# A change to a kernel

A Trainium2 kernel in Tile for eight cores. Each change is traced through the code before it is run; then its result is given, and at the end why.

## The reference

~~~python
import numpy as np
import jax
import jax.numpy as jnp
def _softmax(x, axis=-1):
    return jax.nn.softmax(x, axis=axis)
def _gelu(x):
    return jax.nn.gelu(x, approximate=True)
def _silu(x):
    return jax.nn.silu(x)
def _sigmoid(x):
    return jax.nn.sigmoid(x)
def _layernorm(x, axis=-1, eps=1e-05):
    m = jnp.mean(x, axis=axis, keepdims=True)
    v = jnp.var(x, axis=axis, keepdims=True)
    return (x - m) / jnp.sqrt(v + eps)
def _scatter_add(tgt, idx, src, axis=0):
    return tgt.at[idx].add(src)
def _segment_sum(src, seg, n):
    return jax.ops.segment_sum(src, seg, n)
kernel_name = 'mk_sandwich_d1_jaxref_r8_29403e'
def setup_float32(seed: int=0):
    np.random.seed(seed)
    _w = jnp.asarray
    def _L0_attn_setup():
        import jax, jax.numpy as jnp
        import numpy as np
        import math
        B, L, D, H = (32, 64, 512, 32)
        HD = D // H
        key = jax.random.key(0)
        ks = jax.random.split(key, 9)
        s = 1.0 / math.sqrt(D)
        return {'x': jax.random.normal(ks[0], (B, L, D), jnp.float32), 'Wq': jax.random.normal(ks[1], (D, D), jnp.float32) * s, 'bq': jax.random.normal(ks[2], (D,), jnp.float32) * s, 'Wk': jax.random.normal(ks[3], (D, D), jnp.float32) * s, 'bk': jax.random.normal(ks[4], (D,), jnp.float32) * s, 'Wv': jax.random.normal(ks[5], (D, D), jnp.float32) * s, 'bv': jax.random.normal(ks[6], (D,), jnp.float32) * s, 'Wo': jax.random.normal(ks[7], (D, D), jnp.float32) * s, 'bo': jax.random.normal(ks[8], (D,), jnp.float32) * s}
    _L0_attn_in = _L0_attn_setup()
    def _L0_ffn_setup():
        import jax, jax.numpy as jnp
        import numpy as np
        THRESH_FACTOR = 0.7
        def _bitlinear(x, w, scale):
            w_abs = jnp.abs(w)
            thr = jnp.mean(w_abs) * THRESH_FACTOR
            wq = jnp.sign(w) * (w_abs > thr).astype(w.dtype)
            w_scaled = wq * scale
            return jnp.einsum('bsd,od->bso', x, w_scaled)
        key = jax.random.key(0)
        k1, k2, k3, k4 = jax.random.split(key, 4)
        dim, hidden = (512, 2048)
        x = jax.random.normal(k1, (2, 256, dim), dtype=jnp.float32)
        gate_w = jax.random.normal(k2, (hidden, dim), dtype=jnp.float32) / np.sqrt(dim)
        up_w = jax.random.normal(k3, (hidden, dim), dtype=jnp.float32) / np.sqrt(dim)
        down_w = jax.random.normal(k4, (dim, hidden), dtype=jnp.float32) / np.sqrt(hidden)
        return {'x': x, 'gate_w': gate_w, 'gate_scale': jnp.ones((hidden, 1), jnp.float32), 'up_w': up_w, 'up_scale': jnp.ones((hidden, 1), jnp.float32), 'down_w': down_w, 'down_scale': jnp.ones((dim, 1), jnp.float32)}
    _L0_ffn_in = _L0_ffn_setup()
    _d = {'L0_attn_x': _L0_attn_in['x'], 'L0_attn_Wq': _L0_attn_in['Wq'], 'L0_attn_bq': _L0_attn_in['bq'], 'L0_attn_Wk': _L0_attn_in['Wk'], 'L0_attn_bk': _L0_attn_in['bk'], 'L0_attn_Wv': _L0_attn_in['Wv'], 'L0_attn_bv': _L0_attn_in['bv'], 'L0_attn_Wo': _L0_attn_in['Wo'], 'L0_attn_bo': _L0_attn_in['bo'], 'L0_ffn_gate_w': _L0_ffn_in['gate_w'], 'L0_ffn_gate_scale': _L0_ffn_in['gate_scale'], 'L0_ffn_up_w': _L0_ffn_in['up_w'], 'L0_ffn_up_scale': _L0_ffn_in['up_scale'], 'L0_ffn_down_w': _L0_ffn_in['down_w'], 'L0_ffn_down_scale': _L0_ffn_in['down_scale']}
    _x0 = _d['L0_attn_x']
    _d['L0_attn_x'] = jax.random.normal(jax.random.fold_in(jax.random.key(0), 1), (2, 512, 512), dtype=_x0.dtype)
    del _x0
    return _d
def reference_float32(L0_attn_x, L0_attn_Wq, L0_attn_bq, L0_attn_Wk, L0_attn_bk, L0_attn_Wv, L0_attn_bv, L0_attn_Wo, L0_attn_bo, L0_ffn_gate_w, L0_ffn_gate_scale, L0_ffn_up_w, L0_ffn_up_scale, L0_ffn_down_w, L0_ffn_down_scale):
    def _L0_attn_ref(x, Wq, bq, Wk, bk, Wv, bv, Wo, bo):
        import jax, jax.numpy as jnp
        import numpy as np
        import math
        B, L, D, H = (32, 64, 512, 32)
        HD = D // H
        b, l, d = x.shape
        h, hd = (H, HD)
        q = (x @ Wq.T + bq).reshape(b, l, h, hd).transpose(0, 2, 1, 3)
        k = (x @ Wk.T + bk).reshape(b, l, h, hd).transpose(0, 2, 1, 3)
        v = (x @ Wv.T + bv).reshape(b, l, h, hd).transpose(0, 2, 1, 3)
        scores = jnp.einsum('bhqd,bhkd->bhqk', q, k) / math.sqrt(hd)
        causal = jnp.tril(jnp.ones((l, l), bool))
        scores = jnp.where(causal, scores, -jnp.inf)
        att = jax.nn.softmax(scores, axis=-1)
        out = jnp.einsum('bhqk,bhkd->bhqd', att, v)
        out = out.transpose(0, 2, 1, 3).reshape(b, l, d)
        return out @ Wo.T + bo
    def _L0_ffn_ref(x, gate_w, gate_scale, up_w, up_scale, down_w, down_scale):
        import jax, jax.numpy as jnp
        import numpy as np
        THRESH_FACTOR = 0.7
        def _bitlinear(x, w, scale):
            w_abs = jnp.abs(w)
            thr = jnp.mean(w_abs) * THRESH_FACTOR
            wq = jnp.sign(w) * (w_abs > thr).astype(w.dtype)
            w_scaled = wq * scale
            return jnp.einsum('bsd,od->bso', x, w_scaled)
        gate = _bitlinear(x, gate_w, gate_scale)
        up = _bitlinear(x, up_w, up_scale)
        hidden = jax.nn.silu(gate) * up
        out = _bitlinear(hidden, down_w, down_scale)
        return out
    x = L0_attn_x
    x = x + _layernorm(_L0_attn_ref(_layernorm(x, axis=-1), L0_attn_Wq, L0_attn_bq, L0_attn_Wk, L0_attn_bk, L0_attn_Wv, L0_attn_bv, L0_attn_Wo, L0_attn_bo), axis=-1)
    x = x + _layernorm(_L0_ffn_ref(_layernorm(x, axis=-1), L0_ffn_gate_w, L0_ffn_gate_scale, L0_ffn_up_w, L0_ffn_up_scale, L0_ffn_down_w, L0_ffn_down_scale), axis=-1)
    return x
_drawn_inputs = setup_float32
def setup_float32(seed=0):
    import zlib
    import numpy as np
    out = dict(_drawn_inputs(seed))
    spreads = {'L0_ffn_gate_scale': (1.0, 0.2),
     'L0_ffn_up_scale': (1.0, 0.2),
     'L0_ffn_down_scale': (1.0, 0.2)}
    factors = {}
    for name, (base, spread) in spreads.items():
        noise = np.random.default_rng([zlib.crc32(name.encode()), seed]).standard_normal(out[name].shape)
        drawn = base * np.exp(spread * noise) if base else spread * noise
        out[name] = jnp.asarray(drawn.astype(out[name].dtype))
    for name, factor in factors.items():
        out[name] = (out[name] * factor).astype(out[name].dtype)
    return out
def setup_inputs():
    return {k: jnp.asarray(v).astype(jnp.bfloat16) for k, v in setup_float32(0).items()}
def reference(**inputs):
    out = reference_float32(**{k: v.astype(jnp.float32) for k, v in inputs.items()})
    return jax.tree.map(lambda v: v.astype(jnp.bfloat16), out)
~~~

## The kernel

This version passes the check below. Parts that the changes do not touch are left out, as marked.

~~~python
import concourse.bass as bass
from concourse import mybir
from concourse.replica_groups import CoreAddress, get_dma_mask_from_physical, logical_to_physical_core_id
BF = mybir.dt.bfloat16
F32 = mybir.dt.float32
I32 = mybir.dt.int32
ET = mybir.EngineType
ALU = mybir.AluOpType
ACTF = mybir.ActivationFunctionType
AX = mybir.AxisListType
RG = [list(range(8))]
ALL = ("core_a", "core_b", "hbm")
HG = ("core_b", "hbm")
BIG = -1.0e30
SAFE = 75.0
def input_shard_spec():
    return {
        "L0_attn_x": (None, ALL, None),
        "L0_attn_Wq": (HG, None), "L0_attn_bq": (HG,),
        "L0_attn_Wk": (HG, None), "L0_attn_bk": (HG,),
        "L0_attn_Wv": (HG, None), "L0_attn_bv": (HG,),
        "L0_attn_Wo": (ALL, None),
        "L0_ffn_gate_w": (ALL, None),
        "L0_ffn_up_w": (ALL, None), "L0_ffn_up_scale": (ALL, None),
        "L0_ffn_down_w": (None, ALL),
    }
def kernel(tc, ins, outs):
    nc = tc.nc
    out = outs[0]
    V, A, T, G, S = nc.vector, nc.scalar, nc.tensor, nc.gpsimd, nc.sync
    with (
# ... lines 32 to 34 left out
        tc.psum_pool(name="ps_s", bufs=2) as ps_s,
        tc.psum_pool(name="ps_o", bufs=1) as ps_o,
        tc.psum_pool(name="ps_m", bufs=2) as ps_m,
    ):
        man = tc.manual_schedule(engines={ET.Pool, ET.SP, ET.PE, ET.Activation, ET.DVE})
        man.__enter__()
        x = sb.tile([128, 512], BF, name="x")
        S.dma_start(out=x[:], in_=ins["L0_attn_x"].rearrange("b t d -> (b t) d"))
        A.preload_act_table_set("natural_log_exp_and_others")
        wqkv = sb.tile([128, 3, 512], BF, name="wqkv")
        for i, n in enumerate(("Wk", "Wq", "Wv")):
            S.dma_start(out=wqkv[:, i, :], in_=ins["L0_attn_" + n][:, :])
        gw = sb.tile([128, 2, 512], BF, name="gw")
        S.dma_start(out=gw[:], in_=ins["L0_ffn_gate_w"].rearrange("(t p) d -> p t d", p=128))
        uw = sb.tile([128, 2, 512], BF, name="uw")
        S.dma_start(out=uw[:], in_=ins["L0_ffn_up_w"].rearrange("(t p) d -> p t d", p=128))
        dw = sb.tile([128, 4, 256], BF, name="dw")
        S.dma_start(out=dw[:], in_=ins["L0_ffn_down_w"].rearrange("(t p) d -> p t d", p=128))
        vecs = cp.tile([128, 1], BF, name="vecs")
        with nc.allow_non_contiguous_dma("small vector"):
            S.dma_start(out=vecs[:, 0:1], in_=ins["L0_attn_bq"].rearrange("(p o) -> p o", o=1))
        bvr = cp.tile([1, 4, 128], BF, name="bvr")
        S.dma_start(out=bvr[:], in_=ins["L0_attn_bv"].rearrange("(o r d) -> o r d", o=1, r=1).broadcast_to([1, 4, 128]))
        wo = sb.tile([64, 512], BF, name="wo")
        S.dma_start(out=wo[:], in_=ins["L0_attn_Wo"][:, :])
        gsr = cp.tile([16, 128], BF, name="gsr")
        S.dma_start(out=gsr[:], in_=ins["L0_ffn_gate_scale"].rearrange("(r p) o -> r (p o)", p=128))
        usb = cp.tile([128, 2], BF, name="usb")
        with nc.allow_non_contiguous_dma("small vector"):
            S.dma_start(out=usb[:], in_=ins["L0_ffn_up_scale"].rearrange("(t p) o -> p (t o)", p=128))
        scd = cp.tile([128, 512], BF, name="scd")
        S.dma_start(out=scd[:], in_=ins["L0_ffn_down_scale"].rearrange("h o -> (o h)").partition_broadcast(128))
        bor = cp.tile([1, 512], BF, name="bor")
        S.dma_start(out=bor[:], in_=ins["L0_attn_bo"].rearrange("(o d) -> o d", o=1))
        xh = []
        for h in range(2):
            t = sb.tile([128, 256], BF, name="xh%d" % h)
# ... lines 72 to 75 left out
        idn = cp.tile([128, 128], BF, name="idn")
        G.memset(idn[:], 1.0)
        G.affine_select(out=idn[:], in_=idn[:], compare_op=ALU.is_equal, fill=0.0, base=0,
                        pattern=[[-1, 128]], channel_multiplier=1)
        maskq = cp.tile([128, 128], BF, name="maskq")
# ... lines 81 to 83 left out
        maskk = cp.tile([128, 128], BF, name="maskk")
# ... lines 85 to 87 left out
        fold = cp.tile([128, 128], F32, name="fold")
        epst = cp.tile([128, 1], F32, name="epst")
        V.memset(epst[:], 1e-5)
        zero = cp.tile([128, 1], F32, name="zero")
        V.memset(zero[:], 0.0)
        onef = cp.tile([64, 128], F32, name="onef")
        G.memset(onef[:], 1.0)
        nhalf = cp.tile([128, 1], F32, name="nhalf")
        V.memset(nhalf[:], -0.5)
        onesf = cp.tile([128, 128], F32, name="onesf")
        V.memset(onesf[:], 1.0 / (2048 * 512))
        ones = cp.tile([128, 128], BF, name="ones")
        V.memset(ones[:], 1.0)
        sl = sb.tile([128, 2, 2, 256], BF, name="sl")
        V.memset(sl[:], 0.0)
        dpat = cp.tile([128, 2, 32], BF, name="dpat")
        V.memset(dpat[:], 0.0)
        for a in range(2):
            V.memset(dpat[:, a, 16 * a:16 * a + 16], 1.0)
        vz = sb.tile([128, 4, 4, 2, 32], BF, name="vz")
        V.memset(vz[:], 0.0)
        xg = sb.tile([128, 4, 8, 64], BF, name="xg")
        ms_all = sb.tile([128, 8, 3], F32, name="ms_all")
        og = [sb.tile([128, 8, 32], BF, name="og%d" % h) for h in range(2)]
        wgu = [[sb.tile([128, 8, 4, 128], BF, name="wgu%d%d" % (t, g)) for g in range(2)] for t in range(2)]
        wdn = [sb.tile([128, 8, 512], BF, name="wdn%d" % t) for t in range(2)]
        wot = sb.tile([128, 8, 4, 64], BF, name="wot")
        fin = [sb.tile([128, 8, 256], BF, name="fin%d" % h) for h in range(2)]
# ... lines 116 to 120 left out
        def gather(dst, src):
            n = dst
            nd = len(src.shape) - 1
            ax = " ".join("abc"[:nd])
            s = sem.pop()
            if nd > 1:
                dst = dst.rearrange("p r %s -> p r (%s)" % (ax, ax))
                src = src.rearrange("p %s -> p (%s)" % (ax, ax))
            cc.remote_dma_broadcast_einops(dst, src, remote_sem=s, repeat="R p f -> S p R f")
            cc.wait_inc(s, 16, acquire=[n])
        dm = cp.tile([128, 2, 8, 64], BF, name="dm")
# ... lines 132 to 137 left out
        def residual_moments():
            for h in range(2):
                m = sb.tile([128, 1], F32, name="mvx%d" % h)
                for b in range(2):
                    for d in range(2):
                        r = 64 * d + 32 * b
                        G.tensor_copy(out=m[r:r + 32, :], in_=mv1[64 * b + 32 * h:64 * b + 32 * h + 32, 0:1])
                mvx.append(m)
        def residual(h):
            c = sb.tile([128, 256], F32, name="xc%d" % h)
            G.tensor_scalar(out=c[:], in0=xh[h][:], scalar1=mvx[h][:], scalar2=None, op0=ALU.subtract)
            xc.append(c)
        def stats(src, nm):
            st = wk.tile([src.shape[0], 6], F32, name=nm + "st")
            V.bn_stats(out=st[:], in_=src)
            mv = sb.tile([src.shape[0], 2], F32, name=nm + "mv")
            V.bn_aggr(out=mv[:], in_=st[:])
            return mv
        mv = stats(x[:], "l1")
        pm = cp.tile([128, 2], F32, name="pm")
        V.reduce_sum(out=pm[:], in_=idn[:].rearrange("p (j a d) -> p a j d", j=4, a=2), axis=AX.XY)
        pmq = cp.tile([128, 2], F32, name="pmq")
        V.tensor_scalar(out=pmq[:], in0=pm[:], scalar1=0.25, scalar2=None, op0=ALU.mult)
        hself = cp.tile([128, 8], F32, name="hself")
        V.reduce_sum(out=hself[:], in_=idn[:].rearrange("p (h d) -> p h d", h=8), axis=AX.X)
        hsel = cp.tile([128, 8], BF, name="hsel")
        V.tensor_copy(out=hsel[:], in_=hself[:])
        for d in range(2):
            G.tensor_tensor(out=fold[:, 64 * d:64 * d + 64], in0=idn[:, 0:64], in1=idn[:, 64:128], op=ALU.add)
        lnv = wk.tile([128, 1], F32, name="lnv")
        A.activation(out=lnv[:], in_=mv[:, 1:2], func=ACTF.Ln, bias=epst[:])
        rs1 = wk.tile([128, 1], F32, name="rs1")
        A.activation(out=rs1[:], in_=lnv[:], func=ACTF.Exp, scale=-0.5)
        xn = sb.tile([128, 512], BF, name="xn")
        V.tensor_scalar(out=xn[:], in0=x[:], scalar1=mv[:, 0:1], scalar2=rs1[:], op0=ALU.subtract, op1=ALU.mult)
        wT = sb.tile([128, 3, 4, 128], BF, name="wT")
        def w_transpose(i, cpy):
            tq = ps_m.tile([128, 4, 128], BF, name="tq", tag="m")
            for k in range(4):
                T.transpose(tq[:, k, :], wqkv[:, i, 128 * k:128 * k + 128], idn[:])
            cpy(out=wT[:, i, :, :], in_=tq[:])
        def warm(n, w=512):
            wm = ps_m.tile([128, 512], F32, name="wm", tag="m")
            for _ in range(n):
                T.matmul(wm[:, 0:w], lhsT=idn[:], rhs=wT[:, 0].rearrange("p k c -> p (k c)")[:, 0:w],
                         start=True, stop=True)
        w_transpose(0, A.copy)
        xnt = sb.tile([128, 8, 4, 64], BF, name="xnt")
        tps = [ps_s.tile([128, 3 if i == 0 else 1, 128], BF, name="tp%d" % i, tag="s") for i in range(2)]
        for k in range(4):
            T.transpose(tps[k // 3][:, k % 3, :], xn[:, 128 * k:128 * k + 128], idn[:])
        for b in range(2):
            for i, (cpy, k0, k1) in enumerate(((V.tensor_copy, 0, 3), (A.copy, 3, 4))):
# ... lines 191 to 197 left out
        msum = sb.tile([128, 3], F32, name="msum")
        for i, w in enumerate((gw, uw)):
            junk = wk.tile([128, 1024], BF, name="junk")
            A.activation(out=junk[:], in_=w[:].rearrange("p a b -> p (a b)"), func=ACTF.Abs,
                         accum_out=msum[:, i:i + 1])
        V.tensor_reduce(out=msum[:, 2:3], in_=dw[:].rearrange("p a b -> p (a b)"), axis=AX.X, op=ALU.add,
                        apply_absolute_value=True)
        gather(ms_all[:], msum[:])
        w_transpose(1, A.copy)
        w_transpose(2, V.tensor_copy)
        raw = [sb.tile([128, 2, 4, 128], BF, name="raw%d" % t) for t in range(3)]
        def raw_gu(t, cpy):
            tr = ps_s.tile([128, 2, 4, 128], BF, name="tr", tag="s")
            for g, w in enumerate((gw, uw)):
                for k in range(4):
                    T.transpose(tr[:, g, k, :], w[:, t, 128 * k:128 * k + 128], idn[:])
            cpy(out=raw[t][:], in_=tr[:])
        raw_gu(0, V.tensor_copy)
        raw_gu(1, V.tensor_copy)
        wot_s = sb.tile([128, 4, 64], BF, name="wot_s")
        tw = ps_m.tile([128, 4, 64], BF, name="tw", tag="m")
        for k in range(4):
            T.transpose(tw[:, k, :], wo[:, 128 * k:128 * k + 128], idn[0:64, 0:64])
        A.copy(out=wot_s[:], in_=tw[:])
        trd = ps_o.tile([128, 2, 4, 128], BF, name="trd", tag="po1")
        for t in range(2):
            for d in range(4):
                T.transpose(trd[:, t, d, :], dw[:, d, 128 * t:128 * t + 128], idn[:])
        A.copy(out=raw[2][:], in_=trd[:])
        gather(wot[:], wot_s[:])
        residual(0)
        bqf = cp.tile([128, 1], F32, name="bqf")
        V.tensor_copy(out=bqf[:], in_=vecs[:])
        bqm = cp.tile([128, 1], F32, name="bqm")
        V.tensor_tensor(out=bqm[:], in0=bqf[:], in1=pmq[:, 1:2], op=ALU.mult)
        usf = cp.tile([128, 2], F32, name="usf")
        V.tensor_copy(out=usf[:], in_=usb[:])
        pms = ps_s.tile([128, 24], F32, name="pms", tag="s")
        T.matmul(pms[:], lhsT=onesf[:], rhs=ms_all[:].rearrange("p r c -> p (r c)"), start=True, stop=True)
        tg = ps_m.tile([128, 16], BF, name="tg", tag="m")
        T.transpose(tg[:], gsr[:], idn[0:16, 0:16])
        gsc = cp.tile([128, 16], F32, name="gsc")
        A.copy(out=gsc[:], in_=tg[:])
        mean = sb.tile([128, 3], F32, name="mean")
        V.reduce_sum(out=mean[:], in_=pms[:].rearrange("p (r c) -> p c r", r=8), axis=AX.X)
        thr = sb.tile([128, 2, 3], F32, name="thr")
# ... lines 244 to 246 left out
        def ternary_ops(t, i):
            dst = sb.tile([128, 512], BF, name="tern%d%d" % (t, i))
            src = (raw[t][:, i] if i < 2 else raw[2][:, t]).rearrange("p k c -> p (k c)")
            gt = sb.tile([128, 512], BF, name="gt%d%d" % (t, i))
            lt = sb.tile([128, 512], BF, name="lt%d%d" % (t, i))
# ... lines 252 to 265 left out
        qz = sb.tile([128, 2, 512], BF, name="qz")
        kT = sb.tile([128, 512], BF, name="kT")
        sq = sb.tile([128, 2, 512], BF, name="sq")
        sk = sb.tile([128, 512], BF, name="sk")
        pk = [ps_o.tile([128, 256], F32, name="pk%d" % i, tag="po%d" % i) for i in range(2)]
        pq = [ps_m.tile([128, 256], F32, name="pq%d" % i, tag="m") for i in range(2)]
        def k_proj(i):
            for k in range(4):
                T.matmul(pk[i][:], lhsT=wT[:, 0, k, :], rhs=xg[:, k, 4 * i:4 * i + 4, :].rearrange("p r t -> p (r t)"),
                         start=(k == 0), stop=(k == 3))
        def q_proj(i):
            for k in range(4):
                T.matmul(pq[i][:], lhsT=wT[:, 1, k, :],
                         rhs=xg[:, k, :, 32 * i:32 * i + 32], start=(k == 0), stop=(k == 3))
        def q_evac(i, a):
            V.tensor_scalar(out=qz[:, a, 256 * i:256 * i + 256], in0=pq[i][:], scalar1=bqf[:],
                            scalar2=pmq[:, a:a + 1], op0=ALU.add, op1=ALU.mult)
        q_proj(0)
        k_proj(0)
        k_proj(1)
        q_evac(0, 0)
        A.copy(out=kT[:, 0:256], in_=pk[0][:])
        A.activation(out=qz[:, 1, 0:256], in_=pq[0][:], func=ACTF.Identity, scale=pmq[:, 1:2], bias=bqm[:])
        ops00[1]()
        ops00[2]()
        gather(wgu[0][0][:].rearrange("p r k c -> p r (k c)"), w_c00[:])
        V.tensor_copy(out=kT[:, 256:512], in_=pk[1][:])
        G.tensor_tensor(out=sk[:], in0=kT[:], in1=kT[:], op=ALU.mult)
        def segs(u):
            if u < 2:
                return [(u, 0, 0), (u, 1, 256)]
            return [(a, kb, 256 * a + 128 * (kb - 2)) for a in range(2) for kb in (2, 3)]
        po = [None, None]
        units = [(h, jp, u) for h in range(2) for jp in range(2) for u in range(3)]
        sps, pts = {}, {}
        def s_unit(i):
            h, jp, u = units[i]
            ps = ps_s.tile([128, 2, 512], F32, name="ps", tag="s")
            for (a, kb, o) in segs(u):
                n = 256 - 64 * kb
                for jj in range(2):
                    g = slice(32 * (2 * jp + jj), 32 * (2 * jp + jj) + 32)
                    T.matmul(ps[:, jj, o:o + n], lhsT=kT[g, 128 * kb:128 * kb + 128],
                             rhs=qz[g, a, 256 * h + 64 * kb:256 * h + 256], start=True, stop=True,
                             tile_position=(g.start, 0))
            sps[i] = ps
        def e_unit(i):
            h, jp, u = units[i]
            ps = sps.pop(i)
            pt = wk.tile([128, 2, 512], BF, name="pt", bufs=8)
            if u < 2:
                A.activation(out=pt[:, :, 0:448], in_=ps[:, :, 0:448], func=ACTF.Exp)
            else:
                A.activation(out=pt[:].rearrange("p j (g c) -> p j g c", c=256)[:, :, :, 0:192],
                             in_=ps[:].rearrange("p j (g c) -> p j g c", c=256)[:, :, :, 0:192], func=ACTF.Exp)
            pts[i] = pt
        def d_unit(i):
            h, jp, u = units[i]
            pt = pts[i]
            if u < 2:
                blk = pt[:].rearrange("p j (g c) -> p (j g) c", c=256)[:, :, 0:64]
            else:
                blk = pt[:].rearrange("p j (g c) -> p (j g) c", c=128)[:, :, 0:64]
            (G if u < 2 else V).tensor_tensor(out=blk, in0=blk, in1=dm[:, h, 0:blk.shape[1], :], op=ALU.mult)
        def pv_unit(i):
            h, jp, u = units[i]
            pt = pts.pop(i)
            if jp == 0 and u == 0:
                po[h] = ps_o.tile([128, 2, 256], F32, name="po%d" % h)
                if h == 1:
                    T.matmul(po[h][:].rearrange("p a q -> p (a q)"), lhsT=idn[:],
                             rhs=sl[:, h].rearrange("p a q -> p (a q)"), start=True, stop=False,
                             skip_group_check=True)
            for (a, kb, o) in segs(u):
                n = 256 - 64 * kb
                for jj in range(2):
                    last = (u == 2 and a == 1 and kb == 3)
                    first = (i == 0 and kb == 0)
                    c0 = 64 * jp + 32 * jj
                    c1 = 64 * (1 - jp) + 32 * jj
                    T.matmul(po[h][c0:c0 + 32, 0, 64 * kb:256], lhsT=vz[:, kb, 2 * jp + jj, a, :],
                             rhs=pt[:, jj, o:o + n], start=first, stop=last, tile_position=(0, c0),
                             skip_group_check=True)
                    T.matmul(po[h][c1:c1 + 32, 1, 64 * kb:256], lhsT=dpat[:, a, :],
                             rhs=pt[:, jj, o:o + n], start=first, stop=last, tile_position=(0, c1),
                             skip_group_check=True)
            if i == 0:
                for jj in range(2):
                    for r, z in ((64 + 32 * jj, 0), (32 * jj, 1)):
                        T.matmul(po[0][r:r + 32, z, :], lhsT=sl[:, 0, 0, 0:32], rhs=sl[:, 0, 1, :], start=True,
                                 stop=False, tile_position=(0, r), skip_group_check=True)
        recs, ots = [None, None], [None, None]
        def recips(h):
            lnd = wk.tile([128, 256], F32, name="lnd")
            A.activation(out=lnd[:], in_=po[h][:, 1, :], func=ACTF.Ln)
            recs[h] = wk.tile([128, 256], F32, name="rec")
            A.activation(out=recs[h][:], in_=lnd[:], func=ACTF.Exp, scale=-1.0)
            ots[h] = sb.tile([128, 256], BF, name="ot%d" % h)
        def quotients(h, i):
            r0, r1 = 64 * i, 64 * (1 - i)
            V.tensor_tensor(out=ots[h][r0:r0 + 64, :], in0=po[h][r0:r0 + 64, 0, :], in1=recs[h][r1:r1 + 64, :],
                            op=ALU.mult)
        def send(h):
            s = sem.pop()
            cc.remote_dma_broadcast_einops(og[h][:], ots[h][:].rearrange("p (s t) -> p s t", s=8), remote_sem=s,
                                           rearrange="R p S f -> S p R f")
            cc.wait_inc(s, 16, acquire=[og[h][:]])
        def proj_mm(h, ks, pp=None):
            if pp is None:
                pp = ps_o.tile([128, 512], F32, name="pp%d" % h, tag="po%d" % h)
            for k in ks:
                for d in range(2):
                    for b in range(2):
                        r = 64 * d + 32 * b
                        if k < 0:
                            lhsT, rhs = ones[0:1, 0:32], bor[:, 256 * d:256 * d + 256]
                        else:
                            lhsT, rhs = og[h][:, 4 * b + k, :], wot[:, 4 * d:4 * d + 4, k, :]
                        T.matmul(pp[r:r + 32, 0:256], lhsT=lhsT, rhs=rhs, start=(k < 0), stop=(k == 3),
                                 tile_position=(0, r), skip_group_check=True)
            return pp
        def rsqrt(out_, in_, act, scale=1.0):
            if act:
                l = wk.tile([128, 64], F32, name="lnr")[:, 0:in_.shape[1]]
                A.activation(out=l, in_=in_, func=ACTF.Ln, bias=epst[:], scale=scale)
                A.activation(out=out_, in_=l, func=ACTF.Exp, scale=-0.5)
                return
            v = wk.tile([128, 1], F32, name="veps")
            V.tensor_scalar(out=v[:], in0=in_, scalar1=scale, scalar2=1e-5, op0=ALU.mult, op1=ALU.add)
            G.tensor_tensor(out=out_, in0=v[:], in1=nhalf[:], op=ALU.pow)
        def moments(pp, nm):
            st = sb.tile([128, 2, 6], F32, name=nm + "st")
            V.bn_stats(out=st[:, 0, :], in_=pp[:, 0:256])
            for i in range(2):
                V.tensor_copy(out=st[64 * i:64 * i + 64, 1, :], in_=st[64 - 64 * i:128 - 64 * i, 0, :])
            mm = sb.tile([128, 2], F32, name=nm + "mm")
            V.bn_aggr(out=mm[:], in_=st[:])
            return mm
        class Norm:
            def __init__(self, h, act):
                self.h, self.act = h, act
            def moments(self):
                self.mm = moments(pp[self.h], "l2%d" % self.h)
            def scale2(self):
                self.rs2 = sb.tile([128, 1], F32, name="rs2%d" % self.h)
                rsqrt(self.rs2[:], self.mm[:, 1:2], self.act)
            def centre(self):
                h = self.h
                self.pc = sb.tile([128, 256], F32, name="pc%d" % h)
                V.tensor_scalar(out=self.pc[:], in0=pp[h][:, 0:256], scalar1=self.mm[:, 0:1], scalar2=None,
                                op0=ALU.subtract)
            def x1(self, out_, res):
                V.scalar_tensor_tensor(out=out_, in0=self.pc[:], scalar=self.rs2[:], in1=res, op0=ALU.mult,
                                       op1=ALU.add)
            def raw(self):
                h = self.h
                self.xr = sb.tile([128, 256], BF, name="xr%d" % h)
                self.x1(self.xr[:], xc[h][:])
            def square(self):
                h = self.h
                self.ssq = sb.tile([128, 1], F32, name="ssq%d" % h)
                junk = wk.tile([128, 256], BF, name="sqj")
                A.activation(out=junk[:], in_=self.xr[:], func=ACTF.Square, accum_out=self.ssq[:])
            def row_act(self):
                h = self.h
                xsq = sb.tile([128, 4, 64], BF, name="xsq%d" % h)
                A.activation(out=xsq[:], in_=self.xT[:], func=ACTF.Square)
                sm = pp[h][:, 256:320]
                for k in range(4):
                    T.matmul(sm, lhsT=ones[:], rhs=xsq[:, k, :], start=(k == 0), stop=(k == 3), skip_group_check=True)
                self.bcs = sb.tile([128, 64], F32, name="bcs%d" % h)
                rsqrt(self.bcs[:], sm, True, 1.0 / 512)
            def scale3(self):
                h = self.h
                sm = pp[h][:, 320:321]
                T.matmul(sm, lhsT=fold[:], rhs=self.ssq[:], start=True, stop=True, skip_group_check=True)
                self.rs3 = sb.tile([128, 1], F32, name="rs3%d" % h)
                rsqrt(self.rs3[:], sm, self.act, 1.0 / 512)
            def transpose(self):
                h = self.h
                self.t2 = ps_m.tile([128, 2, 128], BF, name="t2", tag="m")
                for k in range(2):
                    T.transpose(self.t2[:, k, :], self.xr[:, 128 * k:128 * k + 128], idn[:])
            def spread(self):
                h = self.h
                self.xT = sb.tile([128, 4, 64], BF, name="xT%d" % h)
                V.tensor_copy(out=self.xT[:].rearrange("p (d k) t -> p d k t", d=2),
                              in_=self.t2[:].rearrange("p k (d t) -> p d k t", d=2))
            def diagonal(self):
                h = self.h
                self.dg = sb.tile([64, 64], F32, name="dg%d" % h)
                V.tensor_scalar(out=self.dg[:], in0=idn[0:64, 0:64], scalar1=self.rs3[0:64, :], scalar2=None,
                                op0=ALU.mult)
            def row(self):
                h = self.h
                bc = pp[h][:, 256:320]
                T.matmul(bc, lhsT=onef[:], rhs=self.dg[:], start=True, stop=True, skip_group_check=True)
                self.bcs = sb.tile([128, 64], F32, name="bcs%d" % h)
                V.tensor_copy(out=self.bcs[:], in_=bc)
            def scaled(self):
                h = self.h
                self.xTs = sb.tile([128, 4, 64], BF, name="xTs%d" % h)
                V.tensor_tensor(out=self.xTs[:], in0=self.xT[:],
                                in1=self.bcs[:].unsqueeze(1).broadcast_to([128, 4, 64]), op=ALU.mult)
            def wide(self):
                x1w = sb.tile([128, 256], F32, name="x1w%d" % self.h)
                self.x1(x1w[:], xh[self.h][:])
                return x1w
        hid = [sb.tile([128, 16, 64], BF, name="hid%d" % h) for h in range(2)]
        SLOT = ("ssmss", "msmss")
        SUB = ((0, 4), (4, 4), (8, 4), (12, 2), (14, 2))
        def up_mm(h, xT, u, between=lambda: None):
            m0, n = SUB[u]
            tag = SLOT[h][u]
            pg = (ps_m if tag == "m" else ps_s).tile([128, 2, 256], F32, name="pg", tag=tag)
# ... lines 481 to 484 left out
                        T.matmul(pg[:, g, 64 * i:64 * i + 64], lhsT=wgu[t][g][:, r, k, :],
                                 rhs=xT[:, k, :], start=(k == 0), stop=(k == 3))
                if g == 0:
                    between()
            return pg
        def up_raw(h, pg, bcs, u=0):
            m0 = SUB[u][0]
            bc = bcs[:].unsqueeze(1).broadcast_to([128, 4, 64])
            gu = [wk.tile([128, 4, 64], F32, name="gu%d" % g) for g in range(2)]
            for g in range(2):
                V.tensor_tensor(out=gu[g][:], in0=pg[:, g, :].rearrange("p (i t) -> p i t", i=4), in1=bc, op=ALU.mult)
            sg = wk.tile([128, 4, 64], F32, name="sgr")
            for i in range(4):
                m = 2 * ((m0 + i) % 8) + (m0 + i) // 8
                A.activation(out=sg[:, i, :], in_=gu[0][:, i, :], func=ACTF.Silu, scale=gsc[:, m:m + 1])
            G.tensor_tensor(out=hid[h][:, m0:m0 + 4, :], in0=gu[1][:], in1=sg[:], op=ALU.mult)
        def up_act(h, pg, u):
            m0, n = SUB[u]
            sg = wk.tile([128, 256], F32, name="sg")
            for i in range(n):
                m = 2 * ((m0 + i) % 8) + (m0 + i) // 8
                A.activation(out=sg[:, 64 * i:64 * i + 64], in_=pg[:, 0, 64 * i:64 * i + 64], func=ACTF.Silu,
                             scale=gsc[:, m:m + 1])
            V.tensor_tensor(out=hid[h][:, m0:m0 + n, :].rearrange("p a b -> p (a b)"),
                            in0=pg[:, 1, 0:64 * n], in1=sg[:, 0:64 * n], op=ALU.mult)
        def down_mm(h):
            pd = ps_m.tile([128, 512], F32, name="pd", tag="m")
            for m in range(16):
                for d in range(2):
                    T.matmul(pd[64 * d:64 * d + 64, 0:256], lhsT=hid[h][:, m, :],
                             rhs=wdn[m // 8][:, m % 8, 256 * d:256 * d + 256],
                             start=(m == 0), stop=(m == 15), tile_position=(0, 64 * d), skip_group_check=True)
            return pd
        def finish(h, pd, x1w, mm, rs):
            y = wk.tile([128, 256], F32, name="y")
            V.tensor_scalar(out=y[:], in0=pd[:, 0:256], scalar1=mm[:, 0:1], scalar2=None, op0=ALU.subtract)
            yo = sb.tile([128, 256], BF, name="yo%d" % h)
            V.scalar_tensor_tensor(out=yo[:], in0=y[:], scalar=rs[:], in1=x1w[:], op0=ALU.mult, op1=ALU.add)
            return yo
        def store(h, eng):
            for d in range(2):
                for b in range(2):
                    eng.dma_start(
                        out=out[b].rearrange("(r h t) (e f) -> e h t r f", h=2, t=32, e=2)[d, h],
                        in_=fin[h][64 * d + 32 * b:64 * d + 32 * b + 32, :, :])
        s_unit(0)
        e_unit(0)
        V.tensor_tensor(out=sq[:, :, 0:256], in0=qz[:, :, 0:256], in1=qz[:, :, 0:256], op=ALU.mult)
        q_proj(1)
        s_unit(1)
        e_unit(1)
        pv = ps_o.tile([128, 4, 128], F32, name="pv", tag="po0")
        T.matmul(pv[:].rearrange("p t c -> p (t c)"), lhsT=ones[0:1, :], rhs=bvr[:].rearrange("p r d -> p (r d)"),
                 start=True, stop=False, skip_group_check=True)
        def v_proj(t):
            for k in range(4):
                T.matmul(pv[:, t, :], lhsT=xg[:, k, 2 * t:2 * t + 2, :].rearrange("p r t -> p (r t)"),
                         rhs=wT[:, 2, k, :], start=False, stop=(k == 3), skip_group_check=True)
        def v_evac(a):
            V.tensor_copy(out=vz[:, :, :, a, 16 * a:16 * a + 16],
                          in_=pv[:].rearrange("p t (j a d) -> p t j a d", j=4, a=2)[:, :, :, a, :])
        pn = ps_o.tile([128, 2, 4, 8], F32, name="pn", tag="po1")
        def q_norms(ts):
            for t in ts:
                for a in range(2):
                    T.matmul(pn[:, 0, t, :], lhsT=sq[:, a, 128 * t:128 * t + 128], rhs=hsel[:], start=(a == 0),
                             stop=(a == 1))
        todo = []
        dst = {}
        for (t, i) in ((0, 1), (1, 0), (1, 1), (0, 2), (1, 2)):
            w, ops = ternary_ops(t, i)
            out_ = (wgu[t][i][:].rearrange("p r k c -> p r (k c)") if i < 2 else wdn[t][:])
            dst[(t, i)] = (out_, w[:])
            todo += ops
        def dve(n):
            for _ in range(min(n, len(todo))):
                todo.pop(0)()
        d_unit(0)
        for a in range(2):
            q_evac(1, a)
        V.tensor_tensor(out=sq[:, :, 256:512], in0=qz[:, :, 256:512], in1=qz[:, :, 256:512], op=ALU.mult)
        v_proj(0)
        s_unit(2)
        e_unit(2)
        d_unit(1)
        v_proj(1)
        s_unit(3)
        e_unit(3)
        dve(2)
        q_norms((0, 1))
        for t in range(4):
            T.matmul(pn[:, 1, t, :], lhsT=sk[:, 128 * t:128 * t + 128], rhs=hsel[:], start=True, stop=True)
        q_norms((2, 3))
        nmx = sb.tile([128, 2], BF, name="nmx")
        V.tensor_reduce(out=nmx[:], in_=pn[:].rearrange("p i t h -> p i (t h)"), axis=AX.X, op=ALU.max)
        v_proj(2)
        s_unit(4)
        e_unit(4)
        dve(1)
        gather(*dst[(0, 1)])
        d_unit(3)
        pb = ps_m.tile([1, 2, 128], BF, name="pb", tag="m")
        for i in range(2):
            T.transpose(pb[:, i, :], nmx[:, i:i + 1], idn[:])
        v_proj(3)
        bmx = sb.tile([1, 2], F32, name="bmx")
        V.tensor_reduce(out=bmx[:], in_=pb[:], axis=AX.X, op=ALU.max)
        flag = sb.tile([1, 1], I32, name="flag")
        V.tensor_scalar(out=flag[:], in0=bmx[:, 0:1], scalar1=bmx[:, 1:2], scalar2=0.0,
                        op0=ALU.mult, op1=ALU.is_gt)
        s_unit(5)
        e_unit(5)
        v_evac(0)
        v_evac(1)
        dve(2)
        s_unit(6)
        ss = sps[6]
        e_unit(6)
        d_unit(4)
        pv_unit(0)
        fv = nc.values_load(flag[0:1, 0:1], engines=[ET.PE, ET.Activation, ET.DVE], min_val=0, max_val=1,
                            skip_runtime_bounds_check_because="flag is 0 or 1 by construction")
        slow_sem = tc.alloc_semaphore("slow")
        with tc.If(fv > 0):
            slow_attention(nc, tc, slow_sem, sb, ps_o, ps_m, po[0], ss, list(pts.values()), idn, qz, kT, vz, dpat, sl,
                           maskq, maskk)
        pp = [None, None]
        d_unit(2)
        s_unit(7)
        e_unit(7)
        pv_unit(1)
        pv_unit(2)
        dve(1)
        gather(*dst[(1, 0)])
        d_unit(5)
        s_unit(8)
        e_unit(8)
        d_unit(6)
        d_unit(7)
        pv_unit(3)
        pv_unit(4)
        pv_unit(5)
        s_unit(9)
        dve(1)
        recips(0)
        e_unit(9)
        d_unit(8)
        quotients(0, 0)
        quotients(0, 1)
        send(0)
        pv_unit(6)
        pv_unit(7)
        s_unit(10)
        e_unit(10)
        dve(2)
        gather(*dst[(1, 1)])
        pv_unit(8)
        warm(1)
        s_unit(11)
        e_unit(11)
        d_unit(9)
        d_unit(10)
# ... lines 647 to 653 left out
        pv_unit(10)
        n0, n1 = Norm(0, True), Norm(1, False)
        n0.moments()
        pv_unit(11)
# ... lines 658 to 704 left out
        def moments4(h, pd):
            mm = moments(pd, "l4%d" % h)
            rs = sb.tile([128, 1], F32, name="rs4%d" % h)
            rsqrt(rs[:], mm[:, 1:2], True)
            return mm, rs
        pd0 = down_mm(0)
# ... lines 711 to 729 left out
def slow_attention(nc, tc, sem, sb, ps_o, ps_m, po0, ss, pts, idn, qz, kT, vz, dpat, sl, maskq, maskk):
    V, A, T = nc.vector, nc.scalar, nc.tensor
    qn = sb.tile([128, 2, 512], BF, name="qn")
    kn = sb.tile([128, 2, 512], BF, name="kn")
    vd = sb.tile([128, 4, 4, 2, 64], BF, name="vd")
    e = sb.tile([128, 2], F32, name="e")
    ne = sb.tile([128, 2], F32, name="ne")
    mpad = sb.tile([128, 128], BF, name="mpad")
    spt = sb.tile([128, 2, 2, 512], BF, name="spt")
    rec = sb.tile([128, 512], F32, name="srec")
    tm = ps_m.tile([128, 128], BF, name="tm", tag="m")
    pb = [ps_o.tile([128, 512], F32, name="pslow", tag="po1")] * 2
    count = [0]
    def step(eng, *fs):
        if count[0]:
            eng.wait_ge(sem, count[0])
        for f in fs:
            last = f()
        last.then_inc(sem, 1)
        count[0] += 1
    done = {}
    with tc.tile_critical(name="slow", done=done):
# ... lines 752 to 755 left out
        for a in range(2):
            step(V, lambda: V.reduce_sum(out=e[:, a:a + 1], axis=AX.X,
                                         in_=idn[:].rearrange("p (j c) -> p c j", j=4)[:, 16 - 16 * a, :]))
        step(V, lambda: V.tensor_scalar(out=ne[:], in0=e[:], scalar1=-1.0, scalar2=1.0, op0=ALU.mult, op1=ALU.add))
        for a in range(2):
            step(V, lambda: V.tensor_scalar(out=kn[:, a, :], in0=kT[:], scalar1=ne[:, a:a + 1], scalar2=e[:, a:a + 1],
                                            op0=ALU.mult, op1=ALU.add))
            step(V, lambda: V.tensor_copy(out=vd[:, :, :, a, 0:32], in_=vz[:, :, :, a, :]))
            for kb in range(4):
                step(V, lambda: V.tensor_copy(out=vd[:, kb, :, a, 32:64],
                                              in_=dpat[:, a:a + 1, :].broadcast_to([128, 4, 32])))
        step(V, lambda: V.memset(mpad[:], 0.0))
        for qt in range(4):
            w = 128 * (qt + 1)
            for jp in range(2):
                for jj in range(2):
                    step(T, *[lambda a=a: T.matmul(
                        ss[:, a, 0:w], lhsT=qn[64 * jp + 32 * jj:64 * jp + 32 * jj + 32, a, 128 * qt:128 * qt + 128],
                        rhs=kT[64 * jp + 32 * jj:64 * jp + 32 * jj + 32, 0:w], start=True, stop=True,
                        tile_position=(64 * jp + 32 * jj, 0)) for a in range(2)])
                    for a in range(2):
                        step(V, lambda: V.tensor_tensor(out=ss[:, a, w - 128:w], in0=ss[:, a, w - 128:w],
                                                        in1=maskq[:], op=ALU.add))
                        c = 32 * (2 * jp + jj) + 16 * (1 - a)
                        step(V, lambda: V.tensor_reduce(out=mpad[:, c:c + 1], in_=ss[:, a, 0:w], axis=AX.X,
                                                        op=ALU.max, negate=True))
            step(T, lambda: T.transpose(tm[:], mpad[:], idn[:]))
            for a in range(2):
                step(V, lambda: V.scalar_tensor_tensor(
                    out=qn[:, a, 128 * qt:128 * qt + 128], in0=tm[:], scalar=e[:, a:a + 1],
                    in1=qn[:, a, 128 * qt:128 * qt + 128], op0=ALU.mult, op1=ALU.add))
        for jp in range(2):
            for kb in range(4):
                n = 512 - 128 * kb
                q = slice(128 * kb, 512)
                for a in range(2):
                    step(T, *[lambda jj=jj: T.matmul(
                        ss[:, jj, 0:n], lhsT=kn[64 * jp + 32 * jj:64 * jp + 32 * jj + 32, a, 128 * kb:128 * kb + 128],
                        rhs=qn[64 * jp + 32 * jj:64 * jp + 32 * jj + 32, a, q], start=True, stop=True,
                        tile_position=(64 * jp + 32 * jj, 0)) for jj in range(2)])
                    for jj in range(2):
                        step(V, lambda: V.tensor_tensor(out=ss[:, jj, 0:128], in0=ss[:, jj, 0:128],
                                                        in1=maskk[:], op=ALU.add))
                    step(A, lambda: A.activation(out=spt[:, a, :, 0:n], in_=ss[:, :, 0:n], func=ACTF.Exp))
                step(T, *[lambda a=a, jj=jj: T.matmul(
                    pb[jp][64 * jj:64 * jj + 64, q], lhsT=vd[:, kb, 2 * jp + jj, a, :], rhs=spt[:, a, jj, 0:n],
                    start=(kb == 0 and a == 0), stop=(kb == 3 and a == 1), tile_position=(0, 64 * jj),
                    skip_group_check=True) for a in range(2) for jj in range(2)])
            for jj in range(2):
                step(V, lambda: V.reciprocal(out=rec[64 * jj + 32:64 * jj + 64, :],
                                             in_=pb[jp][64 * jj + 32:64 * jj + 64, :]))
                for h in range(2):
                    step(V, lambda: V.tensor_tensor(
                        out=sl[64 * jp + 32 * jj:64 * jp + 32 * jj + 32, h, 0, :].rearrange("p (r t) -> p r t", r=8),
                        in0=pb[jp][64 * jj:64 * jj + 32, :].rearrange("p (r h t) -> p r h t", r=8, h=2)[:, :, h, :],
                        in1=rec[64 * jj + 32:64 * jj + 64, :].rearrange("p (r h t) -> p r h t", r=8, h=2)[:, :, h, :],
                        op=ALU.mult))
        for t in (ss, *pts):
            step(V, lambda: V.memset(t[:], 0.0))
        step(V, lambda: V.memset(sl[:, :, 1, :], 1.0))
        step(T, lambda: T.matmul(po0[:].rearrange("p a q -> p (a q)"), lhsT=idn[:],
                                 rhs=sl[:, 0].rearrange("p a q -> p (a q)"), start=True, stop=False,
                                 skip_group_check=True))
        step(V, lambda: V.memset(qz[:], 0.0))
        step(V, lambda: V.memset(vz[:], 0.0))
        step(V, lambda: V.memset(dpat[:], 0.0))
        done[(sem, count[0])] = [t[:] for t in [qn, kn, vd, e, ne, mpad, spt, rec, tm, qz, vz, dpat, sl, kT, idn,
                                                maskq, maskk, po0, ss, *pts, pb[0]]]
~~~

## The check

Each version is built for the chip and then run in the instruction-level simulator with its race detector on. The run must end, and the outputs must be finite and agree with the reference within bounds. A version can fail by a data race, a semaphore race, a deadlock, NaN or inf, wrong values, a read of memory that it has not written, or a refusal by the build. The simulator fills memory that was never written with NaN and refuses most reads of bytes that still belong to an earlier tile. Tile gives a tile its slot at its first write; tiles of one tag take their slots in the order in which the code first writes them, while other ready work may be reordered; a deadlock over slots is found when the kernel is built.

## Change 1, to the kernel above

~~~diff
--- before.py
+++ after.py
@@ -590,7 +590,7 @@
         bmx = sb.tile([1, 2], F32, name="bmx")
         V.tensor_reduce(out=bmx[:], in_=pb[:], axis=AX.X, op=ALU.max)
         flag = sb.tile([1, 1], I32, name="flag")
-        V.tensor_scalar(out=flag[:], in0=bmx[:, 0:1], scalar1=bmx[:, 1:2], scalar2=0.0,
+        V.tensor_scalar(out=flag[:], in0=bmx[:, 0:1], scalar1=bmx[:, 1:2], scalar2=0.98 * SAFE * SAFE,
                         op0=ALU.mult, op1=ALU.is_gt)
         s_unit(5)
         e_unit(5)
~~~

### Trace

1. The diff has one hunk. In `V.tensor_scalar(out=flag[:], ...)`, the immediate `scalar2` goes from 0.0 to `0.98 * SAFE * SAFE` = 0.98 × 5625 = 5512.5. It touches `flag` [1,1] int32. No bank, semaphore, tag or shape changes. `flag` feeds `values_load` and `tc.If(fv > 0)` around `slow_attention`.

2. Legality: `scalar2` is an fp32 immediate, and 5512.5 is an ordinary value for `is_gt`. The result is still 0 or 1, inside `min_val=0, max_val=1`. This check closes.

3. Which branch runs before and after? `bmx[0]` is the maximum over `pn[:, 0]`, the sums of `qz` squared. `bmx[1]` is the maximum over `pn[:, 1]`, the sums of `kT` squared. Before, any positive product gave flag 1, so the branch always ran. After, `qz` already carries the 0.25 of `pmq`. With normalized x and weights scaled by 1/sqrt(512), each q or k element has variance near 1. A head norm squared over 16 elements averages 16, with a maximum near 50 to 60. The product is about (55/16) × 55 = 190, far below 5512.5. Flag is 0 on every core, and `slow_attention` is skipped.

4. What did the branch supply? It ends with `T.matmul(po0[:]..., lhsT=idn[:], rhs=sl[:, 0]..., start=True)`, which overwrites all of `po[0]`. It also zeroes `pts`, `vz`, `dpat` and `qz`, so later PV matmuls added zeros. Whatever `pv_unit(0)` had left in `po[0]` was discarded. Now that content must be right.

5. Does the exponent stay safe? A score is bounded by sqrt(190), about 14, and exp(14) is about 1.2e6, finite in bf16 and fp32. The masks also hold for the first units: `d_unit(0)`, `d_unit(1)` and `d_unit(2)` each precede the matching `pv_unit`. No fault here.

6. `pv_unit(0)` is traced next. `po[0]` is [128,2,256] F32, 2048 bytes per partition: one bank. Unit 0 is (h=0, jp=0, u=0), with segs (a=0, kb=0, o=0) and (0,1,256).
   - kb=0, jj=0: `po[0][0:32, 0, 0:256]` and `po[0][64:96, 1, 0:256]`, start=True.
   - kb=0, jj=1: partitions 32:64 with z=0, and 96:128 with z=1, start=True.
   - kb=1: the same regions, columns 64:256, start=False, accumulating.

7. Then `if i == 0` issues four more matmuls with start=True: jj=0 gives (64, z=1-less region z=0) and (0, z=1); jj=1 gives (96, z=0) and (32, z=1). The first is more plainly `po[0][64:96, 0, :]`. Their operands come from `sl`, memset to 0.0, so they write zeros to the unused halves. Do they disturb the used halves? The Trainium skill's PSUM page says a first_mm matmul clears the written bits of the whole 2 KiB bank over each quadrant it writes, leaving data. The write at partitions 0:32, z=1 therefore clears the bits of partitions 0:32, z=0, which hold unit 0's numerator. Likewise partitions 64:96, z=1 lose the bits of unit 0's denominator.

8. `pv_unit(1)` is (0,0,1), segs (a=1, kb=0) and (1,1). `first` is False. Its kb=0 matmul on `po[0][0:32, 0, 0:256]` meets clear bits and overwrites all 256 columns; the same page says matmuls complete their PSUM writes in issue order. `dpat[:, 1, :]` has ones only in columns 16:32, so denominator rows 64:80 and 96:112 become exactly 0, and the matching numerator rows become 0 through the zero padding of `vz`.

9. Does a later unit refill them? Unit 2 adds a=0 only for kb=2 and 3, columns 128:256 and 192:256. Units 3 to 5 have jp=1 and write z=1 in partitions 0:64 and z=0 in 64:128. Columns 0:128 of the a=0, jp=0 denominators stay 0.

10. `recips(0)` takes `Ln` of `po[0][:, 1, :]` without a bias: ln(0) = -inf. `Exp` with scale=-1.0 then gives +inf. `quotients(0, 0)` multiplies numerator 0 by inf: NaN. `send(0)` spreads it into the projection.

11. Half 1 differs: `po[1]` gets one whole-bank start matmul before its accumulations, with `sl` still zero. It closes. The left-out lines of `slow_attention` no longer run and cannot help.

12. Forecast: skipping the branch exposes the four late start=True matmuls in `pv_unit(0)`. TensorE order makes the loss certain on every schedule, and no new race or wait is found. Infinity arises first in `lnd`, then NaN in `ots[0]`. The remaining doubt is whether the simulator clears the full zero region.

Verdict before the run: it produces NaN or inf (chance of passing: 23 in 100).

### Result

The version produced NaN or inf.

~~~text
concourse.bass_interp.WorkerFailure: Worker process crashed during simulation: 1 (exit code 1), 2 (exit code 1), 3 (exit code 1), 4 (exit code 1), 5 (exit code 1), 6 (exit code 1), 7 (exit code 1), 8 (exit code 1)
Worker 1 raised bass_rust.NonfiniteError: dt.float32@po0_500_set+256:[[512, 128], [1, 256]]_acted has 4096 nonfinite elements, 12.5%
(The other workers' errors are in this exception's `raised`, and on stderr.)
~~~

## Trying a fix

Steps 7 to 10 found it. The message's 4096 nonfinite elements at `po0` +256 are the z=1 half: 32 rows (64:80, 96:112) times 128 columns, where `Ln` met zero; 12.5% of 128 × 256. Only the late `start=True` is at fault; the quadrants are already cleared.

~~~diff
--- before.py
+++ after.py
@@ -353,5 +353,5 @@
                 for jj in range(2):
                     for r, z in ((64 + 32 * jj, 0), (32 * jj, 1)):
-                        T.matmul(po[0][r:r + 32, z, :], lhsT=sl[:, 0, 0, 0:32], rhs=sl[:, 0, 1, :], start=True,
+                        T.matmul(po[0][r:r + 32, z, :], lhsT=sl[:, 0, 0, 0:32], rhs=sl[:, 0, 1, :], start=False,
                                  stop=False, tile_position=(0, r), skip_group_check=True)
         recs, ots = [None, None], [None, None]
~~~

Each quadrant's kb=0 matmul of unit 0 clears the bits of both halves once. The four zero matmuls then meet clear bits in the unused half and overwrite it with zeros, while unit 0's half keeps its data and bits, so later units add. No count or space changes. The risk left is a value fault in the fast path that NaN hid, since it now supplies all of attention; the printed masks and segments cover every block. Chance of passing: 90 in 100.

The patched version passed the check.

The pass confirms that the one changed flag cures the fault and that the fast path agrees with the reference; the patched version was not run on a chip. Nothing of the change is given up, and no other printed place needs the mend. The branch was likely never taken in this run, so it stays untested here. The forecast's "the printed masks and segments cover every block" goes too far: the filling of `dm`, `d_unit(11)` and `pv_unit(9)` are not printed.

## Why change 1 failed

The rule comes from the Trainium skill's PSUM page: a matmul with `first_mm` clears the written bits of its whole 2 KiB bank in every quadrant it writes, and one without it overwrites where the bit is clear. Before the change the branch was always taken, and its `step(T, lambda: T.matmul(po0[:]...` with `start=True` rewrote the bank.

On a chip the same clearing is measured for trn2, so unit 0's contribution would be lost and the attention would be wrong there too. What `Ln` of zero returns on silicon is not run.

The trace in hindsight. The forecast was right, by the true cause. Step 7 decided it, by finding that the late zero matmuls clear the other half's bits, and steps 8 and 9 give the surviving zeros. Step 3 rested on an estimate of the norms, a product near 190 against 5512.5; worker 1's message agrees with a skipped branch there, and the other seven workers crashed too, with errors that are not printed. Step 12's doubt, whether the simulator clears the full zero region, is settled: it does, and the patched version, which differs only in that flag, passes. The NaN of step 10 in `ots[0]` was not reached, since the simulation stopped at the `Ln`.

To carry over. When a changed condition stops a branch that used to overwrite an accumulator, trace the accumulation left in its place, and check every later `start=True` in the same bank and quadrant, even at disjoint columns, for written bits it clears.
